# A change to a kernel

A Trainium2 kernel in raw Bass. Each change is traced through the code before it is run; then its result is given, and at the end why.

## The inputs

The reference program's inputs, by name, type and shape:

~~~text
x: float32 [1, 256, 1024]
ctx_4096: float32 [1, 4096, 1024]
L0_xattn_Wq: float32 [1024, 1024]
L0_xattn_bq: float32 [1024]
L0_xattn_Wk: float32 [1024, 1024]
L0_xattn_bk: float32 [1024]
L0_attn_Wq_down: float32 [1024, 128]
L0_attn_Wq_up: float32 [128, 1024]
L0_attn_Wq_rope: float32 [1024, 8192]
L0_attn_Wkv_down: float32 [1024, 128]
L0_attn_Wk_up: float32 [128, 1024]
L0_attn_Wv_up: float32 [128, 1024]
L0_attn_Wk_rope: float32 [1024, 64]
L0_attn_Wo: float32 [1024, 1024]
L0_ffn_W1: float32 [4096, 1024]
L0_ffn_b1: float32 [4096]
L0_ffn_W2: float32 [1024, 4096]
L0_ffn_b2: float32 [1024]
~~~

## The kernel

This version passes the check below. Parts that the changes do not touch are left out, as marked.

~~~python
import math
from contextlib import ExitStack
import concourse.bass as bass
from concourse import mybir
ALU = mybir.AluOpType
ACT = mybir.ActivationFunctionType
AX = mybir.AxisListType
F32 = mybir.dt.float32
F32R = mybir.dt.float32r
BF16 = mybir.dt.bfloat16
F16 = mybir.dt.float16
RMAX = bass.bass_isa.ReduceOp.max
# ... lines 13 to 21 left out
ROPE, HEAD, NHEADS, LATENT = 64, 8, 128, 128
GROUP = 4
SLOTS = 3
class Chain:
    def __init__(self, eng, sem, base=0):
        self.eng, self.sem, self.base, self.n = eng, sem, base, 0
    def __call__(self, ins):
        self.n += 1
        ins.then_inc(self.sem, 1)
        self.eng.wait_ge(self.sem, self.base + self.n)
# ... lines 32 to 38 left out
def build(nc, x, ctx_in, Wq, bq, Wk, bk, Wqd, Wqu, Wqr, Wkvd, Wku, Wvu, Wkr, Wo, W1, b1, W2, b2, out):
    _, T, D = x.shape
    _, S, _ = ctx_in.shape
    F = W1.shape[0]
    QT, KT = T // P, D // P
    NCTX = S // HALF
    NF = F // P
    NG = NHEADS // GROUP
    GC = GROUP * ROPE
    assert T == 256 and D == 1024 and QT == 2 and KT == 8 and NCTX == 8 and NF == 32 and NG == 32
# ... lines 49 to 54 left out
    rope_t = Wqr.rearrange("(k p) n -> p k n", p=P)
    wo_t = Wo.rearrange("(k p) n -> p k n", p=P)
    w1_n = W1.rearrange("(n p) d -> n p d", p=P)
# ... lines 58 to 61 left out
    with top:
        def sb(scope, name, shape, dt=F32):
            return scope.enter_context(nc.sbuf_tensor(name, shape, dt))
        def sem(name):
            return top.enter_context(nc.semaphore(name))
        bank = [top.enter_context(nc.psum_tensor(f"bank{i}", [P, HALF], F32)) for i in range(8)]
        ring = [sb(top, f"ring{i}", [P, CH * D]) for i in range(2)]
        xr = sb(top, "xr", [P, QT, D])
        ident = sb(top, "ident", [P, P])
        zero = sb(top, "zero", [P, HALF], F32R)
        bqc, bkc, b2c = (sb(top, n, [P, KT]) for n in ("bqc", "bkc", "b2c"))
        b1rows = sb(top, "b1rows", [NF, P])
        b1c = sb(top, "b1c", [P, NF])
        stats = sb(top, "stats", [P, QT, 2, 6])
        mv = sb(top, "mv", [P, QT, 2])
        exp_table = sb(top, "exp_table", [P, 1])
        lnv = sb(top, "lnv", [P, 8, QT])
        act_all = sb(top, "act_all", [P, 4, KT, T], F32R)
        act_h = [act_all[:, i, :, :] for i in range(2)]
        act_l = [act_all[:, 2 + i, :, :] for i in range(2)]
        am1 = sb(top, "am1", [P, NF])
        am2 = sb(top, "am2", [P, KT * CH])
        ring_ready = [sem(f"ring_ready{i}") for i in range(2)]
        in_x = [sem(f"in_x{t}") for t in range(QT)]
        in_bias, in_down, in_up = sem("in_bias"), sem("in_down"), sem("in_up")
        consts = sem("consts")
        ln_chain, ln_var, ln_sqrt, ln_y = sem("ln_chain"), sem("ln_var"), sem("ln_sqrt"), sem("ln_y")
        out_done = sem("out_done")
        def raw(i, t=CH):
# ... lines 91 to 102 stand in the diff
            act.activation(exp_table[:, :], value, ACT.Exp)
        LN_LINKS = 8
        def layernorm_stats(dve, n, t):
            link = Chain(dve, ln_chain, (n * QT + t) * LN_LINKS)
            for j in range(2):
                link(dve.bn_stats(stats[:, t, j, :], xr[:, t, j * HALF:(j + 1) * HALF]))
            link(dve.bn_aggr(mv[:, t, :], stats[:, t, :, :]))
            dve.tensor_scalar_add(lnv[:, 0, t:t + 1], mv[:, t, 1:2], EPS).then_inc(ln_var, 1)
        def layernorm_root(act, n, t):
            act.wait_ge(ln_var, n * QT + t + 1)
            act.activation(lnv[:, 1, t:t + 1], lnv[:, 0, t:t + 1], ACT.Sqrt).then_inc(ln_sqrt, 1)
        def layernorm_factor(dve, n, t):
            link = Chain(dve, ln_chain, (n * QT + t) * LN_LINKS + 3)
            var, root, r, rr, w, v, rstd = (lnv[:, i, t:t + 1] for i in range(7))
            dve.wait_ge(ln_sqrt, n * QT + t + 1)
            link(dve.reciprocal(r, root))
            link(dve.tensor_tensor(rr, r, r, ALU.mult))
            dve.wait_ge(ln_var, n * QT + t + 1)
            link(dve.tensor_tensor(w, rr, var, ALU.mult))
            link(dve.tensor_scalar(v, w, -0.5, 1.5, ALU.mult, ALU.add))
# ... lines 123 to 137 left out
        with xs:
# ... lines 139 to 158 left out
            IN_Q, IN_SCORES, IN_ATTEND = 8, 3, 2
# ... lines 160 to 166 left out
            def w1_rows(n):
                return w1_n[ds(n, 1)].rearrange("a p d -> p (a d)")
# ... lines 169 to 174 left out
            with nc.Block() as block:
                @block.sync
                def _(sp):
                    for t in range(QT):
                        sp.dma_start(xr[:, t, :], x_t[:, t, :]).then_inc(in_x[t], 16)
                    for c in range(2):
                        load(sp, c, raw(c), wq_t[:, CH * c:CH * c + CH, :])
                    for c in range(2):
                        sp.wait_ge(tb_ready, YT + KT * (c + 1))
                        load(sp, c, raw(c), wk_t[:, CH * c:CH * c + CH, :])
                        load_panel(sp, c, c, w1_n[c])
                    for c in range(2):
                        if c:
                            for q in range(4, IN_Q):
                                load_panel(sp, q, q % 2, w1_n[q])
                        sp.wait_ge(wk_dve, 2 * (c + 1))
                        sp.wait_ge(wk_pool, 2 * (c + 1))
                        load(sp, c, raw(c), ctx_t[c])
                        if not c:
                            for q in (2, 3):
                                load_panel(sp, q, q % 2, w1_n[q])
# ... lines 196 to 218 left out
                def _(pe):
# ... lines 220 to 228 left out
                    landed(pe, 0, USE_WQ)
# ... lines 230 to 233 left out
                    landed(pe, 1, USE_WQ)
# ... lines 235 to 271 left out
                def _(act):
# ... lines 273 to 278 left out
                    def high(u, dst):
                        act.wait_ge(tb_ready, u + 1)
                        act.activation(dst, bank[u % 4][:, :], ACT.Copy).then_inc(tb_hi, 1)
                    def high_q(r):
                        act.wait_ge(ob_ready, r + 1)
                        act.activation(act_h[1][:, r, :], bank[4 + r % 4][:, 0:T], ACT.Identity,
                                       bias=bqc[:, r:r + 1]).then_inc(ob_hi, 1)
                    def high_wk(c):
                        landed(act, c, USE_WK)
                        act.wait_ge(ob_ready, CH * (c + 1))
                        for j in range(CH):
                            act.activation(nat_h(c)[:, j, :], raw(c)[:, j, :], ACT.Copy).then_inc(wk_hi, 1)
# ... lines 291 to 295 left out
                    act.activation(bk_h[:, :], bkc[:, :], ACT.Copy).then_inc(bk_split, 1)
                    for k in range(KT):
                        high(YT + KT + k, WT_h[1][:, k, :])
                        if k % 2:
                            high_q(k // 2)
                    high_wk(0)
                    for r in range(CH, KT):
                        high_q(r)
                    high_wk(1)
                    for i in range(KT):
                        v = KT + i
                        act.wait_ge(ob_ready, v + 1)
                        act.activation(act_h[0][:, i, :], bank[4 + v % 4][:, 0:T], ACT.Copy).then_inc(ob_hi, 1)
                @block.vector
                def _(dve):
# ... lines 311 to 322 left out
                    def low_q(r):
                        dve.wait_ge(ob_hi, r + 1)
                        dve.scalar_tensor_tensor(out=act_l[1][:, r, :], in0=bank[4 + r % 4][:, 0:T],
                                                 scalar=bqc[:, r:r + 1], in1=f32(act_h[1][:, r, :]),
                                                 op0=ALU.add, op1=ALU.subtract).then_inc(ob_lo, 1)
# ... lines 328 to 341 left out
                    for k in range(KT):
                        low(YT + KT + k, WT_l[1][:, k, :], WT_h[1][:, k, :])
                        if k % 2:
                            low_q(k // 2)
                    low_wk(0)
                    for r in range(CH, KT):
                        low_q(r)
# ... lines 349 to 364 left out
            def high_rows(act, b, n):
                landed(act, b, n)
                for j in range(CH):
                    act.activation(nat_h(b)[:, j, :], raw(b)[:, j, :], ACT.Copy).then_inc(n_hi, 1)
            def low_rows(eng, c1, b, js, done):
                for j in js:
                    eng.wait_ge(n_hi, c1 * CH + (j + 1))
                    eng.tensor_tensor(nat_l(b)[:, j, :], raw(b)[:, j, :], f32(nat_h(b)[:, j, :]), ALU.subtract).then_inc(done, 1)
# ... lines 373 to 375 left out
            with nc.Block() as block:
                @block.sync
                def _(sp):
# ... lines 379 to 384 left out
                    with sp.Fori(0, NCTX // 2 - 1) as i:
                        for b in range(2):
                            load_panels(i, b, (0, 1))
                            sp.wait_ge(sb_ready, i * (2 * KT) + KT * (b + 1))
                            load(sp, b, raw(b), ctx_t[ds(i * 2 + (b + 2), 1)].rearrange("a p t d -> p (a t) d"))
                            load_panels(i, b, (2,))
                    for b in range(2):
                        load_panels(NCTX // 2 - 1, b, (0, 1))
                        sp.wait_ge(sb_ready, KT * (NCTX - 1 + b))
                        load(sp, b, raw(b), ctx_t[b])
                        load_panels(NCTX // 2 - 1, b, (2,))
                @block.tensor
                def _(pe):
# ... lines 398 to 403 left out
                    def step(c, b, n_next, ahead):
                        if ahead:
                            landed(pe, 1 - b, n_next)
# ... lines 407 to 421 left out
                    landed(pe, 0, USE_SCORES)
# ... lines 423 to 432 left out
                def _(act):
                    act.sem_inc(s_out, SBANKS)
                    def high(b, k, count):
                        act.wait_ge(sb_ready, count)
                        act.activation(WT_h[b][:, k, :], bank[k % 4][:, :], ACT.Copy).then_inc(sb_hi, 1)
# ... lines 438 to 494 left out
            down_kr = ring[1][:, KT * GC:KT * GC + KT * P].rearrange("p (k n) -> p k n", k=KT)
            down_q = ring[0][:, KT * GC:2 * KT * GC].rearrange("p (k n) -> p k n", k=KT)
            at = ExitStack()
            with at:
# ... lines 499 to 507 left out
                with nc.Block() as block:
                    @block.sync
                    def _(sp):
# ... lines 511 to 516 left out
                        with sp.Fori(0, NCTX // 2 - 1) as i:
                            for b in range(2):
# ... lines 519 to 521 left out
                                load(sp, b, raw(b), ctx_t[ds(i * 2 + (b + 2), 1)].rearrange("a p t d -> p (a t) d"))
                        for b in range(2):
# ... lines 524 to 526 left out
                            load(sp, b, rope_raw(b), rope_t[:, :, b * GC:(b + 1) * GC])
# ... lines 528 to 531 left out
                    def _(pe):
# ... lines 533 to 545 left out
                        def step(c, b, ahead, end=False):
# ... lines 547 to 553 left out
                            for t, q in order:
                                if q == 0 and t < 2:
                                    pe.wait_ge(n_dve, c * 2 + (t + 1))
                                elif q == 0:
# ... lines 558 to 574 left out
                    def _(act):
# ... lines 576 to 580 left out
                        def turned(c1, b):
                            for h in range(2):
                                act.wait_ge(pt_ready, c1 * 2 + (2 + h + 1))
                                act.activation(pt_h[b][:, 2 * h:2 * h + 2, :].rearrange("p t q -> p (t q)"),
                                               bank[2 * b + h][:, :], ACT.Copy).then_inc(pt_hi, 1)
# ... lines 586 to 599 left out
                    def _(dve):
                        dve.sem_inc(pt_lo, 2)
                        def low_p(c1, b):
                            for h in range(2):
                                dve.wait_ge(pt_hi, c1 * 2 + (h + 1))
                                dve.tensor_tensor(pt_l[b][:, 2 * h:2 * h + 2, :].rearrange("p t q -> p (t q)"),
                                                  bank[2 * b + h][:, :],
                                                  f32(pt_h[b][:, 2 * h:2 * h + 2, :].rearrange("p t q -> p (t q)")),
                                                  ALU.subtract).then_inc(pt_lo, 1)
# ... lines 609 to 613 left out
                        def chunk(i, b):
                            c = i * 2 + b
                            low_rows(dve, c, b, (0, 1), n_dve)
                            low_p(c, b)
                            maxima(i, b)
                        low_p(0, 0)
# ... lines 620 to 656 left out
        with ml:
# ... lines 658 to 668 left out
            def by_head(ap):
                return ap.rearrange("p (n d) -> p n d", d=HEAD)
            con_h = [act_h[1], ring[0][:, KT * GC:2 * KT * GC].bitcast(F32R).rearrange("p (k q) -> p k q", k=KT)]
            con_l = [act_l[1], ring[1][:, KT * GC:2 * KT * GC].bitcast(F32R).rearrange("p (k q) -> p k q", k=KT)]
            HT = P // HEAD
            opv_dram = nc.dram_tensor("opv", [NG, P, T], F32, kind="Internal").ap()
            content_dram = [nc.dram_tensor(f"content_{n}", [KT, SLOTS * P, T], F32, kind="Internal").ap() for n in "qk"]
            yt_ready, yt_hi, yt_lo = sem("yt_ready"), sem("yt_hi"), sem("yt_lo")
            d_hi, d_lo = sem("d_hi"), sem("d_lo")
            e_ready, e_out, kr_hi, kr_lo, k_spread = sem("e_ready"), sem("e_out"), sem("kr_hi"), sem("kr_lo"), sem("k_spread")
            v_ready, v_hi, v_lo = sem("v_ready"), sem("v_hi"), sem("v_lo")
            con_ready, con_hi, con_lo = sem("con_ready"), sem("con_hi"), sem("con_lo")
            stored = [sem(f"stored{u}") for u in range(KT // 2)]
            def store_content(sp, u, i):
                tiles = slice(2 * u, 2 * u + 2)
                for s in range(SLOTS):
                    part = con_l if s == 2 - i else con_h
                    sp.dma_start(content_dram[i][tiles, s * P:(s + 1) * P, :].rearrange("t p q -> p t q"),
                                 f32(part[i][:, tiles, :])).then_inc(stored[u], 16)
            w_hi, w_hi2, w_lo = sem("w_hi"), sem("w_hi2"), sem("w_lo")
# ... lines 689 to 700 stand in the diff
                pool.wait_ge(w_hi2, g + 1)
                pool.tensor_tensor(half_of(l, 1), half_of(r, 1), f32(half_of(h, 1)), ALU.subtract).then_inc(w_lo, 1)
            SHIFT = 10.0 * math.log(2.0)
            filled, cleared, perm = sem("filled"), sem("cleared"), sem("perm")
            with ExitStack() as pr, nc.Block() as block:
                downs = (down_kr, down_q[:, :, 0:P], down_q[:, :, P:2 * P])
                down_h = sb(pr, "down_h", [P, KT, 3 * P], F32R)
                down_l = sb(pr, "down_l", [P, KT, 3 * P], F32R)
                up_q, up_k, up_v = (sb(pr, n, [P, D]) for n in ("up_q", "up_k", "up_v"))
                by_dim = [sb(pr, f"by_dim_{n}", [P, KT, HEAD, HT]) for n in "qk"]
                cq, ckv = sb(pr, "cq", [P, T]), sb(pr, "ckv", [P, T])
                @block.sync
                def _(sp):
                    for dst, w in ((up_q, Wqu), (up_k, Wku), (up_v, Wvu)):
                        sp.dma_start(dst[:, :], w).then_inc(in_up, 16)
                    sp.wait_ge(kr_hi, 2)
                    for b in range(QBUF):
                        sp.dma_start(f32(kmix[0:ROPE, b * GROUP:(b + 1) * GROUP, :]),
                                     f32(krope[0:ROPE, 1, :]).unsqueeze(1).to_broadcast([ROPE, GROUP, T])).then_inc(k_spread, 16)
                    for i in range(2):
                        sp.wait_ge(con_lo, i + 1)
                        store_content(sp, 0, i)
# ... lines 723 to 737 left out
                def _(pe):
# ... lines 739 to 749 left out
                    for u in range(KT // 2):
                        for i, c in enumerate((cq, ckv)):
# ... lines 752 to 755 left out
                            elif n == 2:
# ... lines 757 to 766 left out
                def _(act):
                    layernorm_root(act, 1, 1)
                    act.wait_ge(in_down, 64)
                    for i in range(3):
                        act.activation(down_h[:, :, i * P:(i + 1) * P], downs[i], ACT.Copy).then_inc(d_hi, 1)
                    for kk in range(KT // 2):
                        act.wait_ge(yt_ready, kk + 1)
                        act.activation(act_h[0][:, 2 * kk:2 * kk + 2, :].rearrange("p k q -> p (k q)"),
                                       bank[kk][:, :], ACT.Copy).then_inc(yt_hi, 1)
                    act.wait_ge(in_up, 48)
                    for dst, w in zip(by_dim, (up_q, up_k)):
                        act.activation(dst[:, :, :, :], w[:, :].rearrange("p (t h d) -> p t d h", h=HT, d=HEAD), ACT.Copy).then_inc(perm, 1)
                    load_exp(act, ident[:, 0:1])
                    act.wait_ge(e_ready, 1)
                    for s, rows in enumerate((slice(ROPE, P), slice(0, ROPE))):
                        act.activation(krope[rows, s, :], bank[6][rows, 0:T], ACT.Copy).then_inc(kr_hi, 1)
                    for i, dst in enumerate((cq, ckv)):
                        act.wait_ge(e_ready, i + 2)
                        act.activation(dst[:, :], bank[4 + i][:, 0:T], ACT.Copy).then_inc(e_out, 1)
                    high_w(act, 0)
                    for n in range(KT):
                        u, i = n // 2, n % 2
                        act.wait_ge(con_ready, n + 1)
                        act.activation(con_h[i][:, 2 * u:2 * u + 2, :].rearrange("p k q -> p (k q)"),
                                       bank[4 + n % 4][:, :], ACT.Copy).then_inc(con_hi, 1)
                    for kt in range(QT):
                        for h in range(2):
                            act.wait_ge(v_ready, 2 * kt + h + 1)
                            act.activation(value_part(kt, h, 0), by_head(bank[2 * kt + h][:, :]), ACT.Copy).then_inc(v_hi, 1)
# ... lines 796 to 839 left out
            w1_ready, w1_max = sem("w1_ready"), sem("w1_max")
# ... lines 841 to 860 left out
            def combine(dve, tile, op):
# ... lines 862 to 865 left out
                elif op == 1:
                    dve.wait_ge(o_sum, tile * 3 + 1)
                    dve.tensor_tensor(o, o, part(tile, 2), ALU.add).then_inc(o_sum, 1)
                elif op == 2:
# ... lines 870 to 873 left out
            def ot_high(act, kk):
                act.activation(act_h[1][:, 2 * kk:2 * kk + 2, :], oT[:, 2 * kk:2 * kk + 2, :], ACT.Copy).then_inc(ot_hi, 1)
            def ot_low(dve, kk):
                dve.wait_ge(ot_hi, kk + 1)
                pair = slice(2 * kk, 2 * kk + 2)
                dve.tensor_tensor(act_l[1][:, pair, :], oT[:, pair, :], f32(act_h[1][:, pair, :]), ALU.subtract).then_inc(ot_lo, 1)
            FIRST = -2
            def valid(g):
                return 0 <= g < NG
            with ExitStack() as hd, nc.Block() as block:
                for buffers, p in ((wh, "h"), (wl, "l")):
                    buffers.append(sb(hd, f"w{p}1", [P, KT, GC], F32R))
                qrope = [sb(hd, f"qrope{i}", [P, GROUP, T], F32R) for i in range(QBUF)]
                w1p = sb(hd, "w1p", [P, D])
                LATE = IN_Q + NCTX
                ph, pl = ([sb(hd, f"p{n}{i}", [P, GROUP, QT, T], F16) for i in range(2)] for n in "hl")
                pv_parts = [sb(hd, "pv_parts", [P, 4, T]), rows_q]
                @block.sync
                def _(sp):
                    def content(g):
                        b = g % QBUF
                        if g % 8 == 0:
                            sp.wait_ge(stored[g // 8], 2 * SLOTS * 16)
                        if g >= QBUF:
                            sp.wait_ge(st_ready, (g - QBUF + 1) * GROUP)
                        own = slice(b * GROUP, (b + 1) * GROUP)
                        columns = slice((g % 4) * GROUP * T, (g % 4 + 1) * GROUP * T)
                        for dst, i in ((qmix[b], 0), (kmix[:, own, :], 1)):
                            src = content_dram[i][g // 4].rearrange("(r h) q -> r (h q)", h=HT)
                            sp.dma_start(f32(dst[ROPE:ROPE + SLOTS * HEAD, :, :]).rearrange("p h q -> p (h q)"),
                                         src[:, columns]).then_inc(mix_ready[b], 16)
                    def duplicate(g, pair):
                        b = g % QBUF
                        sp.wait_ge(q_hi, g * GROUP + 2 * pair + 2)
                        for s in range(2):
# ... lines 909 to 918 stand in the diff
                        if valid(g + 2):
                            content(g + 2)
                        if valid(g - 4):
# ... lines 922 to 933 stand in the diff
                    def rope_q(g, pair, k0):
                        if not valid(g):
                            return
                        b = g % 2
                        if k0 % 4 == 0:
                            pe.wait_ge(w_lo, g * 2 + k0 // 4 + 1)
                        if k0 == 0 and g:
                            pe.wait_ge(q_lo, (g - 1) * GROUP + 2 * (pair + 1))
                        for k in (k0, k0 + 1):
                            last = product(pe, bank[pair][:, 0:T],
                                           (wh[b][:, k, pair * P:(pair + 1) * P], wl[b][:, k, pair * P:(pair + 1) * P]),
                                           (act_h[0][:, k, :], act_l[0][:, k, :]), k == 0, k == KT - 1)
                        if k == KT - 1:
                            last.then_inc(q_ready, 1)
                    def scores_q(g, h):
                        if not valid(g):
                            return
                        b, n = g % QBUF, g * GROUP + h
                        if h == 0:
                            pe.wait_ge(mix_ready[b], (g // QBUF + 1) * 2 * 16)
                        if h % 2 == 0:
                            pe.wait_ge(dup_ready[b][h // 2], (g // QBUF + 1) * 2 * 16)
                        if n >= 2:
                            pe.wait_ge(nm_ready, n - 1)
                        for t in range(QT):
                            last = pe.matmul(bank[3 + h % 2][:, t * T:(t + 1) * T], qmix[b][0:96, h, t * P:(t + 1) * P],
                                             kmix[0:96, b * GROUP + h, :], start=True, stop=True)
                        last.then_inc(mx_ready, 1)
                    def turn_max(g):
                        if not valid(g):
# ... lines 964 to 970 left out
                    def scores_k(g, h):
                        if not valid(g):
                            return
                        b, n = g % QBUF, g * GROUP + h
                        if h == 0:
                            pe.wait_ge(m_row, g + 1)
                        if h % 2 == 0:
                            pe.wait_ge(q_lo, n + 2)
                        if n >= 2:
                            pe.wait_ge(p_lo, n - 1)
                        for kt in range(QT):
                            o = bank[5 + h % 2][:, kt * T:(kt + 1) * T]
                            keys = slice(kt * P, (kt + 1) * P)
                            pe.matmul(o, krope[:, h % 2, keys], qrope[b][:, h, :], start=True, stop=False)
                            last = pe.matmul(o, kmix[0:100, b * GROUP + h, keys], qmix[b][0:100, h, :], start=False, stop=True)
                        last.then_inc(st_ready, 1)
                    def attend(g):
                        if not valid(g):
                            return
                        if g == 0:
                            pe.wait_ge(val_ready, 2 * QT)
                        else:
                            pe.wait_ge(o_staged, g)
                        pe.wait_ge(p_lo, (g + 1) * GROUP)
                        steps = [(kt, p) for kt in range(QT) for p in (ph, pl)]
                        for kt, p in steps:
                            for h in range(GROUP):
                                last = pe.matmul(bank[7][h * VW:(h + 1) * VW, 0:T], V16[:, kt, g * GROUP + h, :],
                                                 p[g % 2][:, h, kt, :], start=(kt, p) == steps[0], stop=(kt, p) == steps[-1],
                                                 skip_group_check=True)
                        last.then_inc(pv_ready, 1)
# ... lines 1002 to 1032 stand in the diff
                            if g >= 2:
                                act.wait_ge(q_ready, (g - 1) * 2)
                            high_w(act, g)
                    def high_q(g, pair):
                        if not valid(g):
                            return
                        act.wait_ge(q_ready, g * 2 + pair + 1)
                        for s in range(2):
                            r = slice(s * ROPE, (s + 1) * ROPE)
                            act.activation(qrope[g % QBUF][r, 2 * pair + s, :], bank[pair][r, 0:T], ACT.Copy).then_inc(q_hi, 1)
                    def max_rows(g):
                        if not valid(g):
                            return
                        act.wait_ge(nt_ready, g + 1)
                        act.activation(qmix[g % QBUF][96:100, :, :],
                                       bank[2][0:GROUP, 0:T].unsqueeze(1).to_broadcast([GROUP, GROUP, T]), ACT.Copy,
                                       bias=SHIFT / RSQRT).then_inc(m_row, 1)
                    def exps(g, h):
                        if not valid(g):
                            return
                        n = g * GROUP + h
                        act.wait_ge(st_ready, n + 1)
                        act.activation(bank[5 + h % 2][:, :], bank[5 + h % 2][:, :], ACT.Exp, scale=RSQRT).then_inc(ex_ready, 1)
                    def high_p(g, h):
                        if not valid(g):
                            return
                        n = g * GROUP + h
                        act.wait_ge(ex_ready, n + 1)
                        if g >= 2:
# ... lines 1062 to 1080 stand in the diff
                                ot_high(act, kk)
                    act.wait_ge(o_norm, NG // 4 - 2)
                    ot_high(act, KT // 2 - 2)
                @block.vector
                def _(dve):
                    def maxima(g, h):
                        if valid(g):
                            dve.wait_ge(mx_ready, g * GROUP + h + 1)
                            dve.tensor_reduce(nmax[g % 2][:, :, h:h + 1], bank[3 + h % 2][:, :].rearrange("p (t k) -> p t k", t=QT),
                                              axis=AX.X, op=ALU.max, negate=True).then_inc(nm_ready, 1)
                    def low_q(g, pair):
                        if not valid(g):
                            return
                        dve.wait_ge(q_hi, g * GROUP + 2 * (pair + 1))
                        for s in range(2):
                            h = 2 * pair + s
                            own, other = slice(s * ROPE, (s + 1) * ROPE), slice((1 - s) * ROPE, (2 - s) * ROPE)
                            dve.tensor_tensor(qrope[g % QBUF][other, h, :], bank[pair][own, 0:T], f32(qrope[g % QBUF][own, h, :]),
                                              ALU.subtract).then_inc(q_lo, 1)
                    def low_p(g, h):
                        if valid(g):
                            dve.wait_ge(p_hi, g * GROUP + h + 1)
                            dve.tensor_tensor(pl[g % 2][:, h, :, :].rearrange("p k q -> p (k q)"), bank[5 + h % 2][:, :],
                                              ph[g % 2][:, h, :, :].rearrange("p k q -> p (k q)"), ALU.subtract).then_inc(p_lo, 1)
                    def maximum_w1(n):
                        dve.wait_ge(w1_ready, (n - LATE) * 16 + 16)
                        dve.tensor_reduce(am1[:, n:n + 1], w1p[:, :], axis=AX.X, op=ALU.max,
                                          apply_absolute_value=True).then_inc(w1_max, 1)
                    def combine_next(g):
                        if g >= 8:
# ... lines 1111 to 1127 stand in the diff
                        if g == NG - 2:
                            for kk in range(KT // 2 - 2):
                                ot_low(dve, kk)
                    stage_outputs(dve, NG - 1)
                    for op in range(4):
                        combine(dve, NG // 4 - 2, op)
                    ot_low(dve, KT // 2 - 2)
                @block.gpsimd
                def _(pool):
                    def values():
                        for kt in range(QT):
                            for h in range(2):
                                r = by_head(vrest[:, kt, h * HALF:(h + 1) * HALF])
                                pool.tensor_copy(value_part(kt, h, 1), r).then_inc(val_mid, 1)
                                pool.wait_ge(val_mid, 2 * kt + h + 1)
                                pool.tensor_tensor(value_part(kt, h, 2), r, value_part(kt, h, 1), ALU.subtract).then_inc(val_ready, 1)
                    for g in range(FIRST, NG):
                        if valid(g + 3):
                            if g + 3 >= 2:
                                pool.wait_ge(q_ready, (g + 2) * 2)
                            split_w(pool, g + 3)
                        if g == FIRST + 1:
                            values()
        ff = ExitStack()
        with ff:
# ... lines 1153 to 1176 left out
            with nc.Block() as block:
                @block.sync
                def _(sp):
                    for g in range(NG - 3, NG):
                        load_outputs(sp, g)
                    for c in range(2):
                        sp.wait_ge(wo_dve, DVE_ROWS * (c + 1))
                        sp.wait_ge(wo_pool, (CH - DVE_ROWS) * (c + 1))
                        load(sp, c, raw(c), w1_t[c])
                    with sp.Fori(0, NW1 // 2 - 1) as i:
                        for b in range(2):
                            sp.wait_ge(hb_ready, i * (2 * KT) + KT * (b + 1))
                            load(sp, b, raw(b), w1_t[ds(i * 2 + (b + 2), 1)].rearrange("a p j n -> p (a j) n"))
                    for b in range(2):
                        sp.wait_ge(hb_ready, KT * (NW1 - 1 + b))
                        load(sp, b, raw(b), w2_t[:, CH * b:CH * b + CH, 0:D])
                @block.tensor
                def _(pe):
                    pe.sem_inc(hp_ready, CH)
                    pe.wait_ge(o_staged, NG)
# ... lines 1197 to 1213 left out
                    def first_step():
                        for k in range(KT):
# ... lines 1216 to 1225 left out
                            elif k >= 2:
# ... lines 1227 to 1269 left out
                def _(act):
                    def scale_rows(b, n, j, inverse):
                        if j == 0:
                            landed(act, b, n)
                        act.activation(raw(b)[:, j, :], raw(b)[:, j, :], ACT.Copy, scale=inverse).then_inc(t_ready, 1)
                    def high(c1, b, k):
                        act.wait_ge(b_ready, c1 * KT + (4 + k + 1))
                        act.activation(W_h[b][:, k, :], rnd[k % 4][:, :], ACT.Copy).then_inc(b_hi, 1)
# ... lines 1278 to 1283 left out
                    def step(c, b, n2, inverse, first=False, tiles=TILES_AT):
                        act.wait_ge(hp_ready, c * CH + CH)
                        for k in range(KT):
                            high(c + 1, 1 - b, k)
                            for j in (SCALE_AT_FIRST if first else SCALE_AT)[k]:
                                scale_rows(b, n2, j, inverse(j))
                            for j in tiles[k]:
                                if j == 0 and not first:
                                    act.wait_ge(r_max, c * CH - (CH - 1))
                                biased(c, b, j)
                    for c in range(2):
                        for j in range(CH):
                            if j == 0:
                                landed(act, c, USE_WO)
                            act.activation(WO_h[c][:, j, :], raw(c)[:, j, :], ACT.Copy).then_inc(wo_hi, 1)
                    act.wait_ge(o_norm, NG // 4)
# ... lines 1300 to 1307 left out
                    for kk in range(KT // 2):
                        act.wait_ge(y3_ready, kk + 1)
                        pair = slice(2 * kk, 2 * kk + 2)
                        act.activation(absy[:, pair, :].rearrange("p k q -> p (k q)"), bank[4 + kk][:, :], ACT.Abs).then_inc(ab1, 1)
                        act.activation(yT[:, pair, :].rearrange("p k q -> p (k q)"), bank[4 + kk][:, :], ACT.Copy).then_inc(y3_out, 1)
# ... lines 1313 to 1317 left out
                    def high_y(p):
                        for k in (2 * p, 2 * p + 1):
                            act.wait_ge(q1_b, k + 1)
                            act.activation(act_h[0][:, k, :], yT[:, k, :], ACT.Copy).then_inc(q1_hi, 1)
# ... lines 1322 to 1329 left out
                    step(0, 0, USE_W1 + 1, w1_rows(2), first=True, tiles=TILES_AT_FIRST)
# ... lines 1331 to 1360 left out
                def _(dve):
# ... lines 1362 to 1399 left out
                    for c in range(2):
                        for j in range(CH):
                            if c == 1 and j == 2:
                                for op in range(4):
                                    combine(dve, NG // 4 - 1, op)
# ... lines 1405 to 1433 left out
                    def columns_y(kk):
                        dve.wait_ge(ab1, kk + 1)
                        pair = slice(2 * kk, 2 * kk + 2)
                        link(dve.tensor_reduce(colmax1[:, pair], absy[:, pair, :], axis=AX.X, op=ALU.max))
                        dve.tensor_scalar(inl1[:, pair], colmax1[:, pair], THRESHOLD, None, ALU.is_le).then_inc(y_inl, 1)
# ... lines 1439 to 1459 left out
                    def scaled_y(p):
                        pair = slice(2 * p, 2 * p + 2)
                        dve.tensor_tensor(yT[:, pair, :], yT[:, pair, :], rsx[:, :].unsqueeze(1).to_broadcast([P, 2, T]),
# ... lines 1463 to 1496 left out
            with nc.Block() as block:
# ... lines 1498 to 1503 left out
                def _(sp):
                    with sp.Fori(0, NQ - 1) as i:
                        for b in range(2):
                            sp.wait_ge(j_ready, i * (2 * KT) + KT * (b + 1))
                            load(sp, b, raw(b), w2_t[:, CH * b:CH * b + CH, ds(i * D + D, D)])
# ... lines 1509 to 1513 left out
                def _(pe):
# ... lines 1515 to 1523 left out
                    def step(c, b, nq, ahead, first=False):
                        for k in range(KT):
                            if k < KT - LAG:
                                if not first:
                                    turn(c, b, k + LAG)
                            elif ahead:
# ... lines 1530 to 1551 left out
                    step(0, 0, 0, True, first=True)
# ... lines 1553 to 1560 left out
                def _(act):
                    def scale_rows(c1, b, n, j):
                        if j == 0:
                            landed(act, b, n)
                        act.activation(raw(b)[:, j, :], raw(b)[:, j, :], ACT.Copy,
                                       scale=rw2[:, CH * b + j:CH * b + j + 1]).then_inc(t2_ready, 1)
                    def high(c1, k):
                        act.wait_ge(j_rnd, c1 * KT + (4 + k + 1))
                        act.wait_ge(j_done, c1 * KT + (k + 1))
                        act.activation(V_h[:, k, :], rnd[k % 4][:, :], ACT.Copy).then_inc(j_hi, 1)
                    def high_h(nq, k):
                        n = nq * KT + k
                        act.wait_ge(q2_b, n + 1)
                        act.activation(hq_h[:, ds(n, 1), :].rearrange("p a q -> p (a q)"),
                                       hT[:, ds(n, 1), :].rearrange("p a q -> p (a q)"), ACT.Copy).then_inc(q2_hi, 1)
# ... lines 1576 to 1579 left out
                    def step(c, b, n1, nq, more, first=False):
                        for k in range(KT):
                            for j in SCALE2_AT[k] if n1 is not None and not first else ():
                                scale_rows(c + 1, 1 - b, n1, j)
                            if k < KT - LAG:
                                if not first:
                                    high(c, k + LAG)
                            elif n1 is not None:
# ... lines 1588 to 1590 left out
                    step(0, 0, USE_W2, 0, True, first=True)
# ... lines 1592 to 1610 left out
                def _(dve):
# ... lines 1612 to 1639 left out
                    def step(c, b, nq, ahead, more, first=False):
                        for k in range(KT):
                            if k < KT - LAG:
                                if not first:
                                    rounded(c, k + LAG, nq)
                            elif ahead:
# ... lines 1646 to 1649 left out
                            elif more:
                                low_h(nq * KT + (KT + k))
                    step(0, 0, 0, True, True, first=True)
# ... lines 1653 to 1690 left out
~~~

## The check

Each version is built for the chip and then run in the instruction-level simulator with its race detector on. The run must end, and the outputs must be finite and agree with the reference within bounds. A version can fail by a data race, a semaphore race, a deadlock, NaN or inf, wrong values, a read of memory that it has not written, or a refusal by the build. The simulator fills memory that was never written with NaN and refuses most reads of bytes that still belong to an earlier tile.

## Change 1, to the kernel above

~~~diff
--- before.py
+++ after.py
@@ -91,12 +91,15 @@
             return ring[i][:, :].rearrange("p (t d) -> p t d", t=t)
         def rope_raw(i):
             return ring[i][:, 0:KT * GC].rearrange("p (k n) -> p k n", k=KT)
+        def rope_raw_pair(i):
+            return ring[i][:, :].rearrange("p (k n) -> p k n", k=KT)
         def load(sp, i, view, src):
             sp.dma_start(view, src).then_inc(ring_ready[i], 16)
         def landed(eng, i, n):
             eng.wait_ge(ring_ready[i], n * 16 + 16)
         USE_WQ, USE_WK, USE_SCORES, USE_ATTEND, USE_ROPE = 0, 1, 2, 6, 10
-        USE_WO = USE_ROPE + NG // 2
+        SINGLE = 8
+        USE_WO = USE_ROPE + SINGLE // 2 + (NG - SINGLE) // 4
         USE_W1 = USE_WO + 1
         USE_W2 = USE_W1 + 4
         def load_exp(act, value):
@@ -689,12 +692,19 @@
             wh, wl = ([sb(ml, f"w{p}0", [P, KT, GC], F32R)] for p in "hl")
             def half_of(tile, half):
                 return tile[:, 4 * half:4 * half + 4, :]
+            def raw_w(eng, g):
+                if g < SINGLE:
+                    landed(eng, g % 2, USE_ROPE + g // 2)
+                    return rope_raw(g % 2)
+                pair = g // 2
+                landed(eng, pair % 2, USE_ROPE + SINGLE // 2 + (pair - SINGLE // 2) // 2)
+                return rope_raw_pair(pair % 2)[:, :, (g % 2) * GC:(g % 2 + 1) * GC]
             def high_w(act, g):
-                landed(act, g % 2, USE_ROPE + g // 2)
-                act.activation(half_of(wh[g % 2], 0), half_of(rope_raw(g % 2), 0), ACT.Copy).then_inc(w_hi, 1)
+                r = raw_w(act, g)
+                act.activation(half_of(wh[g % 2], 0), half_of(r, 0), ACT.Copy).then_inc(w_hi, 1)
             def split_w(pool, g):
-                landed(pool, g % 2, USE_ROPE + g // 2)
-                h, l, r = wh[g % 2], wl[g % 2], rope_raw(g % 2)
+                r = raw_w(pool, g)
+                h, l = wh[g % 2], wl[g % 2]
                 pool.tensor_copy(half_of(h, 1), half_of(r, 1)).then_inc(w_hi2, 1)
                 pool.wait_ge(w_hi, g + 1)
                 pool.tensor_tensor(half_of(l, 0), half_of(r, 0), f32(half_of(h, 0)), ALU.subtract).then_inc(w_lo, 1)
@@ -909,10 +919,6 @@
                             h = 2 * pair + s
                             sp.dma_start(f32(qmix[b][0:ROPE, h, :]),
                                          f32(qrope[b][s * ROPE:(s + 1) * ROPE, h, :])).then_inc(dup_ready[b][pair], 16)
-                    def next_w1(n):
-                        if n > LATE:
-                            sp.wait_ge(w1_max, n - LATE)
-                        sp.dma_start(w1p[:, :], w1_n[n]).then_inc(w1_ready, 16)
                     for g in range(FIRST, NG + 1):
                         if valid(g - 2):
                             store_outputs(sp, g - 2)
@@ -922,12 +928,12 @@
                             load_outputs(sp, g - 4)
                         if valid(g + 2):
                             duplicate(g + 2, 0)
-                        if 0 <= g + 2 < 6:
-                            store_content(sp, 1 + (g + 2) // 2, (g + 2) % 2)
+                        if g == FIRST:
+                            store_content(sp, 1, 0)
+                        if 0 <= g + 2 < 5:
+                            store_content(sp, 1 + (g + 3) // 2, (g + 3) % 2)
                         if valid(g + 2):
                             duplicate(g + 2, 1)
-                        if valid(g) and g % 2 == 0:
-                            next_w1(LATE + g // 2)
                     store_outputs(sp, NG - 1)
                 @block.tensor
                 def _(pe):
@@ -1002,31 +1008,45 @@
                     for g in range(FIRST, NG + 1):
                         rope_q(g + 2, 0, 0)
                         rope_q(g + 2, 0, 2)
+                        scores_k(g, 0)
+                        rope_q(g + 2, 0, 4)
                         scores_q(g + 1, 0)
+                        rope_q(g + 2, 1, 0)
                         scores_q(g + 1, 1)
-                        rope_q(g + 2, 0, 4)
-                        rope_q(g + 2, 1, 0)
-                        scores_k(g, 0)
+                        rope_q(g + 2, 0, 6)
+                        rope_q(g + 2, 1, 2)
                         scores_k(g, 1)
-                        rope_q(g + 2, 0, 6)
                         scores_q(g + 1, 2)
-                        rope_q(g + 2, 1, 2)
-                        scores_q(g + 1, 3)
                         rope_q(g + 2, 1, 4)
                         rope_q(g + 2, 1, 6)
+                        scores_q(g + 1, 3)
                         scores_k(g, 2)
+                        attend(g - 1)
                         turn_max(g + 1)
-                        attend(g - 1)
                         scores_k(g, 3)
                 @block.scalar
                 def _(act):
-                    def load_w(g):
-                        if 2 <= g < NG + 2:
-                            b = g % 2
+                    def next_w1(n):
+                        if n > LATE:
+                            act.wait_ge(w1_max, n - LATE)
+                        act.dma_start(w1p[:, :], w1_n[n]).then_inc(w1_ready, 16)
+                    def load_w(step):
+                        g = step + 4
+                        if 2 <= g < SINGLE:
                             act.wait_ge(w_lo, (g - 1) * 2)
-                            if valid(g):
-                                load(act, b, rope_raw(b), rope_t[:, :, g * GC:(g + 1) * GC])
+                            load(act, g % 2, rope_raw(g % 2), rope_t[:, :, g * GC:(g + 1) * GC])
+                        first = SINGLE // 2
+                        pair = first if step == 4 else (step + 5) // 2
+                        if step == 4 or (step > 4 and step % 2 == 1):
+                            b = pair % 2
+                            if pair < first + 2:
+                                act.wait_ge(w_lo, (SINGLE - 2 + b + 1) * 2)
+                                act.wait_ge(stored[first - 1], 2 * SLOTS * 16)
                             else:
+                                act.wait_ge(w_lo, (2 * pair - 2) * 2)
+                            if pair < NG // 2:
+                                load(act, b, rope_raw_pair(b), rope_t[:, :, pair * 2 * GC:(pair + 1) * 2 * GC])
+                            elif pair < NG // 2 + 2:
                                 load(act, b, raw(b), wo_t[:, CH * b:CH * b + CH, :])
                     def next_w(g):
                         if valid(g):
@@ -1062,19 +1082,21 @@
                             act.wait_ge(pv_ready, g - 1)
                         act.activation(ph[g % 2][:, h, :, :].rearrange("p k q -> p (k q)"), bank[5 + h % 2][:, :], ACT.Copy).then_inc(p_hi, 1)
                     for g in range(FIRST, NG):
-                        load_w(g + 4)
+                        load_w(g)
                         next_w(g + 3)
                         exps(g, 0)
                         high_p(g, 0)
+                        high_q(g + 2, 0)
+                        if valid(g) and g % 2 == 0:
+                            next_w1(LATE + g // 2)
                         exps(g, 1)
-                        high_q(g + 2, 0)
                         high_p(g, 1)
                         high_q(g + 2, 1)
                         exps(g, 2)
                         high_p(g, 2)
+                        max_rows(g + 1)
                         exps(g, 3)
                         high_p(g, 3)
-                        max_rows(g + 1)
                         if g == NG - 2:
                             for kk in range(KT // 2 - 2):
                                 act.wait_ge(o_norm, 2 * kk + 2)
@@ -1111,17 +1133,17 @@
                             combine(dve, (g - 8) // 4, (g - 8) % 4)
                     for g in range(FIRST, NG):
                         maxima(g + 1, 0)
-                        combine_next(g)
                         maxima(g + 1, 1)
                         low_p(g, 0)
+                        low_q(g + 2, 0)
                         maxima(g + 1, 2)
+                        low_p(g, 1)
                         maxima(g + 1, 3)
-                        low_p(g, 1)
-                        low_q(g + 2, 0)
                         low_q(g + 2, 1)
-                        low_p(g, 2)
                         if valid(g - 1):
                             stage_outputs(dve, g - 1)
+                        low_p(g, 2)
+                        combine_next(g)
                         low_p(g, 3)
                         if valid(g) and g % 2 == 1:
                             maximum_w1(LATE + g // 2)
~~~

### Trace

1. The hunks in order.
   - Constants: `rope_raw_pair` views a whole ring tile. `SINGLE = 8`. `USE_WO` is recounted.
   - `raw_w` picks a ring slot and a use count for `high_w` and `split_w` (semaphore `ring_ready`).
   - SP: `next_w1` leaves; `store_content` is regrouped (`stored[1..3]`).
   - PE: order of `rope_q` (banks 0, 1), `scores_q` (3, 4), `scores_k` (5, 6), `attend` (7) and `turn_max`.
   - ACT: gains `next_w1` (`w1p`, `w1_ready`, `w1_max`). `load_w` now takes the step and loads pairs (ring, `w_lo`, `stored[3]`). `high_q` and `max_rows` move.
   - DVE: `low_q`, `low_p`, `stage_outputs` and `combine_next` move.

2. Shapes. A ring tile is `[P, CH * D]`. CH is 4, since two loads of CH tiles cover KT = 8, so a row is 4096 floats. With k = 8, `rope_raw_pair` gives n = 512 = 2·GC. The source `rope_t[:, :, pair * 2 * GC:(pair + 1) * 2 * GC]` is also 512 wide. Pair 15 ends at 8192 = NHEADS·ROPE. The slice for odd g is columns 256..511. Shapes agree.

3. Do the use counts agree? Singles g = 0..7 use 10..13 on each ring. Pairs 4..15 number twelve, six per ring: `USE_ROPE + 4 + (pair - 4) // 2` gives 14 for pairs 4 and 5, and 19 for pairs 14 and 15. `USE_WO` = 10 + 4 + 24 // 4 = 20, the next count. The last block's waits follow from it. This closes.

4. `load_w`, first trips. Step -2 has g = 2 and waits `w_lo` >= 2 (group 0 split), then loads ring 0. Step 3 has g = 7 and waits for 12 (group 5). At step 4 g is 8, so no single; pair = 4, b = 0, wait (8 - 2 + 0 + 1)·2 = 14, so group 6, the last single in ring 0, is split. At step 5 pair = 5, b = 1, wait 16, so group 7. `w_lo` also covers ACT's half, since the pool waits for `w_hi` before subtracting. Group 8 is needed by `next_w(8)` at step 5, after step 4's load.

5. `load_w`, middle trip. Step 7: pair = 6, wait (12 - 2)·2 = 20, groups 8 and 9 split, which are pair 4 in ring 0. The pool splits group 9 at its step 6, after `q_ready` >= 16 (group 7), and ACT ran `high_w(9)` at step 6. Group 12 is read at step 9. No cycle.

6. `load_w`, last trips. Step 25: pair 15, wait 56. Step 27: pair 16 is not below NG // 2, so Wo goes into ring 0 after `w_lo` >= 60; groups 28 and 29 are split. Step 29: pair 17, wait 64, all groups split, Wo into ring 1. The ACT loop is `for g in range(FIRST, NG)`, so step 31 also runs. There `step > 4 and step % 2 == 1` holds and pair = 36 // 2 = 18. Neither load arm is taken, but does the wait still run? `act.wait_ge(w_lo, (2 * pair - 2) * 2)` stands in the `else` of `if pair < first + 2`, ahead of the load tests and outside them. So ACT waits for (36 - 2)·2 = 68.

7. Can `w_lo` reach 68? `split_w` increments it twice per group: once for `half_of(l, 0)` and once for `half_of(l, 1)`. The pool loop calls `split_w(pool, g + 3)` only under `valid(g + 3)`, for groups 1..31, and group 0 belongs to the block before. Two times 32 is 64. `rope_q` confirms the base: it waits `g * 2 + k0 // 4 + 1`, which for g = 31, k0 = 4 is 64, so priming is not part of the scheme. No printed line adds four more. ACT stops at the head of step 31, before `exps(31, 0)`. DVE then waits in `low_p(31, 0)` for `p_hi`, and PE waits on `p_lo` in `scores_k(31, 2)`. Nothing they do raises `w_lo`. The old `load_w(g)` was bounded by `2 <= g < NG + 2`, so its largest wait was (33 - 1)·2 = 64. This is a certain hang.

8. Pair loads cover the upper ring halves, where `con_h[1]` and `con_l[1]` live. Are the stores from there finished? SP issues (1,0) and (1,1) at step -2, (2,0) at -1, (2,1) at 0, (3,0) at 1 and (3,1) at 2: each once. ACT at step 4 waits only for `stored[3]` >= 96. `stored[1]` is first waited on in `content(8)` at SP step 6 and `stored[2]` in `content(16)` at step 14. ACT has no wait on `stored[1]` or `stored[2]` for the stores of u = 1 and 2 before its load. The Trainium skill's DMA page says completion is not FIFO per issuing engine. It also says the semaphore write on each SDMA engine follows that engine's earlier writes, and these stores span 128 partitions, so they may use all 16 engines. The chip may then be safe, but a detector that goes by semaphores alone could report a race. This stays possible and is not settled by the printed lines.

9. PE, ACT and DVE order at step g. `scores_k(g, 0)` needs `m_row` >= g + 1, given by `max_rows(g)` in step g - 1. `low_q(g + 2, 0)` on DVE stands before `maxima(g + 1, 2)`. It needs `high_q(g + 2, 0)` and thus `rope_q(g + 2, 0, 6)`, which PE issues before `scores_k(g, 1)` and `scores_q(g + 1, 2)`. `stage_outputs(g - 1)` before `low_p(g, 2)` needs `attend(g - 1)`, behind `scores_k(g, 2)`, whose wait `p_lo` >= 4g + 1 is met by `low_p(g, 0)`. `max_rows(g + 1)` needs `turn_max(g + 1)`, which now follows `attend(g - 1)`; that waits for `p_lo` 4g and for earlier staging. No cycle appears there.

10. `next_w1` on ACT: at g = 0 there is no wait. At g = 2 it waits `w1_max` >= 1, which DVE gives at the end of step 1 and which needs only ACT's step 1. Every refill of `w1p` follows the reduction that read it, and `LATE + g // 2` pairs with `maximum_w1` at odd g. This closes.

11. Weighing. The wait for 68 on a semaphore that ends at 64 cannot be met on any schedule. The store overlap of step 8 comes earlier in time but depends on how DMAs of one queue are ordered, so it ranks below. The forecast is a deadlock, with ACT held at the start of step 31.

Verdict before the run: it deadlocks (chance of passing: 3 in 100).

### Result

The version deadlocked.

~~~text
DeadlockException: Deadlock detected!
simulate(): machine quiescent with 15 timeline(s) still parked — deadlock:
  The program has branches, so an instruction said to be still to come may never run.
  Core 0: ACT is stuck at I-8389 (EventSemaphore, just before kernel.py:1075): w_lo (Sem166) is 64 and must be >= 68. Everything found on this core that adds to it has run; PL I-9527 (TensorTensor, kernel.py:712) is the last in program order.
  Core 0: PE is stuck at I-7304 (Matmult, kernel.py:990): p_lo (Sem191) is 124 and must be >= 125. DVE I-9272 (TensorTensor, kernel.py:1125) would add 1, but DVE is stuck at it; 3 more instructions would add to it.
  Core 0: DVE is stuck at I-9272 (TensorTensor, kernel.py:1125): p_hi (Sem190) is 124 and must be >= 125. ACT I-8393 (Activation, kernel.py:1083) would add 1, but comes 3 instructions after I-8389, where ACT is stuck; 3 mor
~~~

## Trying a fix

Steps 6 and 7 of the trace found this: ACT's `w_lo` is 64 and must be >= 68, the wait of step 31 with `pair` 18. Bounding `pair` on the outer condition removes that wait and keeps both Wo loads; PE's and DVE's 125 only follow.

~~~diff
--- before.py
+++ after.py
@@ -1038,5 +1038,5 @@
                         first = SINGLE // 2
                         pair = first if step == 4 else (step + 5) // 2
-                        if step == 4 or (step > 4 and step % 2 == 1):
+                        if pair < NG // 2 + 2 and (step == 4 or (step > 4 and step % 2 == 1)):
                             b = pair % 2
                             if pair < first + 2:
~~~

The largest `pair` let through is 17, at step 29, whose wait is 64, the final value of `w_lo`. Step 31 then goes straight to `exps(31, 0)`, which releases `p_hi` and `p_lo`. No load or use count changes. The remaining risk is the overlap of step 8 or a fault in the later blocks, which the hang kept from running. ACT had passed its pair loads without a reported race, so a pass is likely. Chance of passing: 86 in 100.

The patched version passed the check.

The pass confirms that the wait for 68 was the fault. It does not show that a chip tolerates the overlap of step 8 (not run on a chip). The patch cures the fault: it removes only a wait that guarded no load, and gives up neither an overlap nor a part of the change. The printed code shows no other place that needs mending. No hunk was tested alone.

## Why change 1 failed

The deciding rule is in the code: a `wait_ge` above the highest count that its semaphore reaches is never met. Before the change, `2 <= g < NG + 2` enclosed both the wait and the loads, so a trip with nothing to load waited for nothing. The bound on `pair` restores that. The same instructions would hang a chip too (not run).

The trace in hindsight. The forecast of a deadlock was right, and steps 6 and 7 decided it.

Step 8, "ACT at step 4 waits only for `stored[3]` >= 96", is false: it first waits for `w_lo` >= 14. Step 10, "needs only ACT's step 1", is false: DVE reaches `maximum_w1` in step 1 behind `maxima`, which waits for PE's `mx_ready`, and that call itself waits for `w1_ready`. Neither changes the finding.

The patched version keeps step 8's stores and waits, so the checker accepts them. The stores are on SP's queue and the load on ACT's, so what stands between them is waits, ACT's wait for `stored[3]` among them; the chip side rests on how the stores are spread and stays open (not run). The pass also settles the orders of steps 9 and 10 for the simulator. Step 2 inferred `CH`, and step 9 used `stage_outputs`, whose body is left out.

To carry over. When a loop's prefetch is regrouped so that one trip serves several tiles, compute the wait for the last trips, including those that load nothing, and compare it with the semaphore's final count.
